# Re-pipelining of the q/k/v stage of the ViT tower over ACT, DVE, PE and Pool, with earlier h0 and chunk loads

A Trainium2 kernel in raw Bass, reviewed for correctness before it was run.

## The reference

~~~python
import numpy as np
import jax
import jax.numpy as jnp
def _softmax(x, axis=-1):
    return jax.nn.softmax(x, axis=axis)
def _gelu(x):
    return jax.nn.gelu(x, approximate=True)
def _silu(x):
    return jax.nn.silu(x)
def _sigmoid(x):
    return jax.nn.sigmoid(x)
def _layernorm(x, axis=-1, eps=1e-05):
    m = jnp.mean(x, axis=axis, keepdims=True)
    v = jnp.var(x, axis=axis, keepdims=True)
    return (x - m) / jnp.sqrt(v + eps)
def _scatter_add(tgt, idx, src, axis=0):
    return tgt.at[idx].add(src)
def _segment_sum(src, seg, n):
    return jax.ops.segment_sum(src, seg, n)
kernel_name = 'mk_vit_tower_d1_tok_img1024_r4_ce68cd'
def setup_inputs(seed: int=0):
    np.random.seed(seed)
    _w = jnp.asarray
    def _rec_inputs():
        import jax
        import jax.numpy as jnp
        _rk = jax.random.key(seed)
        x = -0.00150118 + 0.499729 * jax.random.normal(jax.random.fold_in(_rk, 1), (16, 256, 64, 2), jnp.float32)
        return x
    x = _rec_inputs()
    def _L0_tok_setup():
        import jax, jax.numpy as jnp
        import numpy as np
        import math
        H = 256
        N = 64
        CH = 1
        SEQ_L = 256
        key = jax.random.key(seed)
        k1, k2, k3, k4 = jax.random.split(key, 4)
        log_dt = jax.random.uniform(k1, (H,), dtype=jnp.float32, minval=math.log(0.001), maxval=math.log(0.1))
        inv_A_real = jnp.log(0.5 * jnp.ones((H, N), jnp.float32)) + 0.1 * jax.random.normal(k2, (H, N), dtype=jnp.float32)
        A_imag = jnp.broadcast_to(math.pi * jnp.arange(N, dtype=jnp.float32), (H, N)).copy()
        B_ri = jax.random.normal(k3, (H, N, 2), dtype=jnp.float32) * 0.5
        C_ri = jax.random.normal(k4, (CH, H, N, 2), dtype=jnp.float32) * 0.5
        return {'log_dt': log_dt, 'inv_A_real': inv_A_real, 'A_imag': A_imag, 'B_ri': B_ri, 'C_ri': C_ri, 'L': SEQ_L}
    _L0_tok_all = _L0_tok_setup()
    _L0_tok_in = {k: v for k, v in _L0_tok_all.items() if k in ('log_dt', 'inv_A_real', 'A_imag', 'B_ri')}
    del _L0_tok_all
    def _L0_attn_setup():
        import jax, jax.numpy as jnp
        import numpy as np
        DIM = 256
        HEADS = 16
        HIDDEN = 1024
        EPS_ATTN = 1e-06
        EPS_LN = 1e-05
        def layer_norm(x, g, b):
            mu = jnp.mean(x, axis=-1, keepdims=True)
            var = jnp.var(x, axis=-1, keepdims=True)
            return (x - mu) * jax.lax.rsqrt(var + EPS_LN) * g + b
        key = jax.random.key(seed)
        ks = jax.random.split(key, 8)
        s = 0.02
        return {'x': jax.random.normal(ks[0], (4, 1024, DIM), jnp.float32), 'norm1_g': jnp.ones((DIM,), jnp.float32), 'norm1_b': jnp.zeros((DIM,), jnp.float32), 'qkv_w': jax.random.normal(ks[1], (3 * DIM, DIM), jnp.float32) * s, 'proj_w': jax.random.normal(ks[2], (DIM, DIM), jnp.float32) * s, 'proj_b': jnp.zeros((DIM,), jnp.float32), 'norm2_g': jnp.ones((DIM,), jnp.float32), 'norm2_b': jnp.zeros((DIM,), jnp.float32), 'fc1_w': jax.random.normal(ks[3], (HIDDEN, DIM), jnp.float32) * s, 'fc1_b': jnp.zeros((HIDDEN,), jnp.float32), 'fc2_w': jax.random.normal(ks[4], (DIM, HIDDEN), jnp.float32) * s, 'fc2_b': jnp.zeros((DIM,), jnp.float32)}
    _L0_attn_all = _L0_attn_setup()
    _L0_attn_in = {k: v for k, v in _L0_attn_all.items() if k in ('norm1_g', 'norm1_b', 'qkv_w', 'proj_w', 'proj_b', 'norm2_g', 'norm2_b', 'fc1_w', 'fc1_b', 'fc2_w', 'fc2_b')}
    del _L0_attn_all
    def _L0_ffn_setup():
        import jax, jax.numpy as jnp
        import numpy as np
        D_MODEL = 256
        DEPTH = 8
        M = 2 ** DEPTH
        N_INTERNAL = M - 1
        B, T = (8, 1024)
        def _leaf_probs(gate):
            BT = gate.shape[0]
            lp = jnp.ones((BT, M), dtype=gate.dtype)
            for level in range(DEPTH):
                n = 2 ** level
                half = M // (2 * n)
                g = gate[:, n - 1:2 * n - 1]
                f = jnp.stack([1.0 - g, g], axis=-1)
                f = jnp.broadcast_to(f[..., None], (BT, n, 2, half))
                lp = lp * f.reshape(BT, M)
            return lp
        key = jax.random.key(seed)
        ks = jax.random.split(key, 7)
        x = jax.random.normal(ks[0], (B, T, D_MODEL), dtype=jnp.float32)
        Wq = jax.random.normal(ks[1], (D_MODEL, D_MODEL), dtype=jnp.float32) * 0.02
        routers = jax.random.normal(ks[2], (N_INTERNAL, D_MODEL), dtype=jnp.float32) * 0.02
        leaf_keys = jax.random.normal(ks[3], (M, D_MODEL), dtype=jnp.float32) * 0.02
        leaf_values = jax.random.normal(ks[4], (M, D_MODEL), dtype=jnp.float32) * 0.02
        Wout_w = jax.random.normal(ks[5], (D_MODEL, D_MODEL), dtype=jnp.float32) * 0.02
        Wout_b = jax.random.normal(ks[6], (D_MODEL,), dtype=jnp.float32) * 0.02
        return {'x': x, 'Wq': Wq, 'routers': routers, 'leaf_keys': leaf_keys, 'leaf_values': leaf_values, 'Wout_w': Wout_w, 'Wout_b': Wout_b}
    _L0_ffn_all = _L0_ffn_setup()
    _L0_ffn_in = {k: v for k, v in _L0_ffn_all.items() if k in ('Wq', 'routers', 'leaf_keys', 'leaf_values', 'Wout_w', 'Wout_b')}
    del _L0_ffn_all
    return {'x': x, 'L0_tok_log_dt': _L0_tok_in['log_dt'], 'L0_tok_inv_A_real': _L0_tok_in['inv_A_real'], 'L0_tok_A_imag': _L0_tok_in['A_imag'], 'L0_tok_B_ri': _L0_tok_in['B_ri'], 'L0_attn_norm1_g': _L0_attn_in['norm1_g'], 'L0_attn_norm1_b': _L0_attn_in['norm1_b'], 'L0_attn_qkv_w': _L0_attn_in['qkv_w'], 'L0_attn_proj_w': _L0_attn_in['proj_w'], 'L0_attn_proj_b': _L0_attn_in['proj_b'], 'L0_attn_norm2_g': _L0_attn_in['norm2_g'], 'L0_attn_norm2_b': _L0_attn_in['norm2_b'], 'L0_attn_fc1_w': _L0_attn_in['fc1_w'], 'L0_attn_fc1_b': _L0_attn_in['fc1_b'], 'L0_attn_fc2_w': _L0_attn_in['fc2_w'], 'L0_attn_fc2_b': _L0_attn_in['fc2_b'], 'L0_ffn_Wq': _L0_ffn_in['Wq'], 'L0_ffn_routers': _L0_ffn_in['routers'], 'L0_ffn_leaf_keys': _L0_ffn_in['leaf_keys'], 'L0_ffn_leaf_values': _L0_ffn_in['leaf_values'], 'L0_ffn_Wout_w': _L0_ffn_in['Wout_w'], 'L0_ffn_Wout_b': _L0_ffn_in['Wout_b']}
def reference(x, L0_tok_log_dt, L0_tok_inv_A_real, L0_tok_A_imag, L0_tok_B_ri, L0_attn_norm1_g, L0_attn_norm1_b, L0_attn_qkv_w, L0_attn_proj_w, L0_attn_proj_b, L0_attn_norm2_g, L0_attn_norm2_b, L0_attn_fc1_w, L0_attn_fc1_b, L0_attn_fc2_w, L0_attn_fc2_b, L0_ffn_Wq, L0_ffn_routers, L0_ffn_leaf_keys, L0_ffn_leaf_values, L0_ffn_Wout_w, L0_ffn_Wout_b):
    import jax
    import jax.numpy as jnp
    def _L0_tok_ref(log_dt, inv_A_real, A_imag, B_ri, C_ri, L):
        import jax, jax.numpy as jnp
        import numpy as np
        import math
        H = 256
        N = 64
        CH = 1
        SEQ_L = 256
        dt = jnp.exp(log_dt)
        A = -jnp.exp(inv_A_real) + 1j * A_imag
        B = B_ri[..., 0] + 1j * B_ri[..., 1]
        C = C_ri[..., 0] + 1j * C_ri[..., 1]
        dtA = A * dt[:, None]
        dA = (1.0 + dtA / 2) / (1.0 - dtA / 2)
        C_term = C * B[None]
        log_dA = jnp.log(dA)
        V = jnp.exp(log_dA[:, :, None] * jnp.arange(L))
        K = 2.0 * jnp.einsum('chn,hnl->chl', C_term, V).real
        return K.astype(jnp.float32)
    def _L0_attn_ref(x, norm1_g, norm1_b, qkv_w, proj_w, proj_b, norm2_g, norm2_b, fc1_w, fc1_b, fc2_w, fc2_b):
        import jax, jax.numpy as jnp
        import numpy as np
        DIM = 256
        HEADS = 16
        HIDDEN = 1024
        EPS_ATTN = 1e-06
        EPS_LN = 1e-05
        def layer_norm(x, g, b):
            mu = jnp.mean(x, axis=-1, keepdims=True)
            var = jnp.var(x, axis=-1, keepdims=True)
            return (x - mu) * jax.lax.rsqrt(var + EPS_LN) * g + b
        B, N, C = x.shape
        H = HEADS
        d = C // H
        h = layer_norm(x, norm1_g, norm1_b)
        qkv = jnp.einsum('bnc,oc->bno', h, qkv_w)
        qkv = qkv.reshape(B, N, 3, H, d)
        q = jnp.transpose(qkv[:, :, 0], (0, 2, 1, 3))
        k = jnp.transpose(qkv[:, :, 1], (0, 2, 1, 3))
        v = jnp.transpose(qkv[:, :, 2], (0, 2, 1, 3))
        q = jax.nn.elu(q) + 1.0
        k = jax.nn.elu(k) + 1.0
        kv = jnp.einsum('bhnd,bhne->bhde', k, v)
        ksum = jnp.sum(k, axis=2)
        z = 1.0 / (jnp.einsum('bhnd,bhd->bhn', q, ksum) + EPS_ATTN)
        attn_out = jnp.einsum('bhnd,bhde->bhne', q, kv) * z[..., None]
        attn_out = jnp.transpose(attn_out, (0, 2, 1, 3)).reshape(B, N, C)
        attn_out = jnp.einsum('bnc,oc->bno', attn_out, proj_w) + proj_b
        x = x + attn_out
        h = layer_norm(x, norm2_g, norm2_b)
        h = jax.nn.gelu(jnp.einsum('bnc,hc->bnh', h, fc1_w) + fc1_b, approximate=False)
        h = jnp.einsum('bnh,ch->bnc', h, fc2_w) + fc2_b
        return x + h
    def _L0_ffn_ref(x, Wq, routers, leaf_keys, leaf_values, Wout_w, Wout_b):
        import jax, jax.numpy as jnp
        import numpy as np
        D_MODEL = 256
        DEPTH = 8
        M = 2 ** DEPTH
        N_INTERNAL = M - 1
        B, T = (8, 1024)
        def _leaf_probs(gate):
            BT = gate.shape[0]
            lp = jnp.ones((BT, M), dtype=gate.dtype)
            for level in range(DEPTH):
                n = 2 ** level
                half = M // (2 * n)
                g = gate[:, n - 1:2 * n - 1]
                f = jnp.stack([1.0 - g, g], axis=-1)
                f = jnp.broadcast_to(f[..., None], (BT, n, 2, half))
                lp = lp * f.reshape(BT, M)
            return lp
        Bv, Tv, d = x.shape
        q = jnp.einsum('btd,ed->bte', x, Wq)
        q_flat = q.reshape(Bv * Tv, d)
        gate = jax.nn.sigmoid(q_flat @ routers.T)
        leaf_prob = _leaf_probs(gate)
        ret = (leaf_prob @ leaf_values).reshape(Bv, Tv, d)
        return jnp.einsum('btd,ed->bte', ret, Wout_w) + Wout_b
    h = _L0_tok_ref(L0_tok_log_dt, L0_tok_inv_A_real, L0_tok_A_imag, L0_tok_B_ri, x, 256)
    h = h + _L0_attn_ref(_layernorm(h, axis=-1), L0_attn_norm1_g, L0_attn_norm1_b, L0_attn_qkv_w, L0_attn_proj_w, L0_attn_proj_b, L0_attn_norm2_g, L0_attn_norm2_b, L0_attn_fc1_w, L0_attn_fc1_b, L0_attn_fc2_w, L0_attn_fc2_b)
    h = h + _L0_ffn_ref(_layernorm(h, axis=-1), L0_ffn_Wq, L0_ffn_routers, L0_ffn_leaf_keys, L0_ffn_leaf_values, L0_ffn_Wout_w, L0_ffn_Wout_b)
    return h
_drawn_inputs = setup_inputs
def setup_inputs(seed=0):
    import zlib
    import numpy as np
    out = dict(_drawn_inputs(seed))
    spreads = {'L0_attn_norm1_g': (1.0, 0.6),
     'L0_attn_norm1_b': (0.0, 0.8),
     'L0_attn_proj_b': (0.0, 0.409),
     'L0_attn_norm2_g': (1.0, 0.6),
     'L0_attn_norm2_b': (0.0, 2.0),
     'L0_attn_fc1_b': (0.0, 0.8),
     'L0_attn_fc2_b': (0.0, 0.403)}
    factors = {'L0_attn_qkv_w': 8.0,
     'L0_attn_proj_w': 8.0,
     'L0_ffn_Wq': 8.0,
     'L0_ffn_routers': 8.0,
     'L0_ffn_leaf_values': 8.0,
     'L0_ffn_Wout_w': 8.0,
     'L0_ffn_Wout_b': 21.6,
     'L0_tok_inv_A_real': 2.674}
    for name, (base, spread) in spreads.items():
        noise = np.random.default_rng([zlib.crc32(name.encode()), seed]).standard_normal(out[name].shape)
        drawn = base * np.exp(spread * noise) if base else spread * noise
        out[name] = jnp.asarray(drawn.astype(out[name].dtype))
    for name, factor in factors.items():
        out[name] = (out[name] * factor).astype(out[name].dtype)
    return out
~~~

## The kernel before

This version passed the check below.

Parts that the change does not touch are left out, as marked.

~~~python
from contextlib import ExitStack
import concourse.bass as bass
from concourse import mybir
ALU = mybir.AluOpType
ACT = mybir.ActivationFunctionType
F32 = mybir.dt.float32
F32R = mybir.dt.float32r
P = 128
B, H, N, L = 16, 256, 64, 256
D = L
KD = D // P
HALVES = H // P
EPS = 1e-5
EPS_ATTN = 1e-6
NE = 8
NA = P // NE
CH = 16
SUB = 8
CHUNKS = H // CH
PAIRS = CHUNKS // 2
LOGS = 8
HEADS, HD = 16, 16
HPB = P // HD
QW = P + HPB
HID = 1024
JH = HID // P
TT = 4
GT = TT * P
GROUPS = B * H // GT
CQ = B // TT
LEVELS = 8
LEAVES = 256
DVE_U = 17
DVE_POWERS = DVE_U + 4 * (LOGS - 1)
DVE_TABLES = DVE_POWERS + 2 + 3 * 6 + 3
DVE_BCOL = DVE_TABLES + 5
DVE_QKV = DVE_BCOL + KD
DVE_ALL = DVE_QKV + 2
DVE_ROUT = DVE_ALL + 1
DVE_FC1 = DVE_ROUT + 1 + KD
DVE_W2 = DVE_FC1 + 3 + 2 * KD
POOL_TABLES = 16
CREDIT = 64
def vit_tower(nc, logdt, inv_ar, a_im, b_ri, c_ri, n1g, n1b, qkvT, projT, proj_b, n2g, n2b, fc1T, fc1_b,
              fc2T, fc2_b, wq, routersT, leafT, woutT, wout_b, consts, out):
    with ExitStack() as ctx:
# ... lines 47 to 56 left out
        def ps(name, shape):
            return ctx.enter_context(nc.psum_tensor(name, shape, F32))
        sems = []
        paces = ctx.enter_context(nc.semaphore("paces"))
        def sem(name):
            s = ctx.enter_context(nc.semaphore(name))
# ... lines 63 to 80 left out
        X = sb("X", [P, H, NA])
# ... lines 82 to 97 left out
        Y = sb("Y", [P, H, NE])
# ... lines 99 to 114 left out
        W = sb("W", [P, 2, 2, CH, B, 2])
# ... lines 116 to 179 left out
        PS = ps("PS", [P, 8, 512])
        def bank(b, w=512):
            return PS[:, b, 0:w]
        h0s = nc.dram_tensor("h0_scratch", [H, B, 2, P], F32, kind="Internal").ap()
        qs = nc.dram_tensor("q_scratch", [KD, P, HALVES, B * P], F32, kind="Internal").ap()
# ... lines 185 to 198 left out
        qst = [lsem(f"qst{i}") for i in range(KD)]
        kvmm, kvact, kdone = lsem("kvmm"), lsem("kvact"), lsem("kdone")
        ksmm, ksum0, ksum1 = lsem("ksmm"), lsem("ksum0"), lsem("ksum1")
        qfd = lsem("qfd")
        attmm, attdone, attT, attTh, attTl = (lsem(x) for x in ("attmm", "attdone", "attT", "attTh", "attTl"))
# ... lines 204 to 214 left out
        def three(pe, dst, ah, al, bh, bl, start, stop, **kw):
            pe.matmul(dst, ah, bh, start=start, stop=False, **kw)
            pe.matmul(dst, al, bh, start=False, stop=False, **kw)
            return pe.matmul(dst, ah, bl, start=False, stop=stop, **kw)
        @block.sync
        def _(sp):
# ... lines 221 to 232 left out
            for s in sems:
                sp.sem_inc(s, CREDIT)
            def load_c(it, par):
                n = 2 * it + par
                sp.wait_ge(c2done, CREDIT + 2 * (n - 1))
                sp.dma_start(craw[:, par, 0, :, :], c_ri[:, :, bass.ds(n * CH, CH), :].rearrange(
                    "r n h c -> (r n) h c")).then_inc(cld[par], 16)
                for r in range(2):
                    sp.dma_start(craw[r * N:(r + 1) * N, par, 1, :, :],
                                 c_ri[1 - r, :, bass.ds(n * CH, CH), :]).then_inc(cld[par], 16)
            def load_h0(half):
                for par in range(2):
                    sp.wait_ge(h0st[par], CREDIT + 16 * (PAIRS // 2) * (half + 1))
                for cq in range(CQ):
                    sp.dma_start(h0[:, half, cq * TT:(cq + 1) * TT, :],
                                 h0s[half * P:(half + 1) * P, cq * TT:(cq + 1) * TT].rearrange(
                                     "h c b a -> h c (b a)")).then_inc(h0ld, 16)
            with sp.Fori(0, PAIRS // 2 + 1) as it:
                for par in range(2):
                    load_c(it, par)
            sp.wait_ge(dve_set, DVE_ALL)
            sp.wait_ge(pe_set, 2)
            for dst, src in ((fc1raw, fc1T), (fc2raw, fc2T), (projraw, projT), (wqraw, wq),
                             (leafraw, leafT), (woutraw, woutT)):
                sp.dma_start(dst[:, :, :], src.rearrange("(k p) o -> p k o", p=P)).then_inc(ld_w2, 16)
            sp.dma_start(routraw[:, :, 0:LEAVES - 1], routersT.rearrange("(k p) o -> p k o", p=P)).then_inc(
                ld_w2, 16)
            load_h0(0)
            with sp.Fori(PAIRS // 2 + 1, PAIRS) as it:
                for par in range(2):
                    load_c(it, par)
            load_h0(1)
            sp.wait_ge(dve_set, DVE_W2)
            sp.wait_ge(act_set, 11)
            for dst, src in ((pbias, proj_b), (fc2bias, fc2_b), (woutbias, wout_b)):
                sp.dma_start(dst[:, :], src.unsqueeze(0).to_broadcast([P, D])).then_inc(ld_bias, 16)
            def load_q(g):
                sp.wait_ge(attmm, CREDIT + g)
                for k in range(KD):
                    sp.dma_start(qf[:, k, :, :].rearrange("p (h x) t -> p h (x t)", h=HALVES),
                                 qs[k, :, :, bass.ds(g * 2 * P, 2 * P)]).then_inc(qfd, 16)
# ... lines 274 to 278 left out
            for k in range(KD):
                sp.wait_ge(qst[k], CREDIT + 16 * (CQ + 1))
            load_q(0)
            load_q(1)
            for k in range(KD):
                sp.wait_ge(qst[k], CREDIT + 16 * GROUPS)
            load_q(2)
            with sp.Fori(2, GROUPS - 1) as g:
                load_q(g + 1)
                store_out(g - 2)
# ... lines 289 to 293 left out
        def _(pool):
# ... lines 295 to 315 left out
            assert count[0] == POOL_TABLES, count[0]
            def rotate(it, par):
                n = 2 * it + par
                pool.wait_ge(c2done, CREDIT + 2 * (n + 1))
# ... lines 320 to 334 left out
            def scales(half, cq):
                u = half * CQ + cq
                pool.wait_ge(st1, CREDIT + 8 * (u + 1))
                pool.wait_ge(xh1, CREDIT + 6 * u)
                k = CREDIT + 7 * u
                v = mv1[:, :, 1]
                apart(pool)
                pool.tensor_scalar(pst1[:, 0, :], v, EPS, None, ALU.add).then_inc(r1done, 1)
                pool.wait_ge(r1done, k + 1)
                pool.tensor_tensor(pst1[:, 1, :], pst1[:, 0, :], halfpow[:, :], ALU.pow).then_inc(r1done, 1)
# ... lines 345 to 347 left out
                pool.tensor_tensor(pst1[:, 3, :], pst1[:, 2, :], pst1[:, 1, :], ALU.mult).then_inc(r1done, 1)
                pool.wait_ge(r1done, k + 4)
                apart(pool)
                pool.tensor_scalar(pst1[:, 4, :], pst1[:, 3, :], EPS, None, ALU.add).then_inc(r1done, 1)
                pool.wait_ge(r1done, k + 5)
                pool.tensor_tensor(pst1[:, 5, :], pst1[:, 4, :], halfpow[:, :], ALU.pow).then_inc(r1done, 1)
                pool.wait_ge(r1done, k + 6)
                pool.tensor_tensor(pst1[:, 6, :], pst1[:, 5, :], pst1[:, 1, :], ALU.mult).then_inc(r1done, 1)
            pool.wait_ge(dve_set, DVE_POWERS)
            with pool.Fori(0, PAIRS // 2) as it:
                for par in range(2):
                    rotate(it, par)
            scales(0, 0)
            with pool.Fori(PAIRS // 2, PAIRS - 1) as it:
                rotate(it, 0)
                scales(0, it - PAIRS // 2 + 1)
                rotate(it, 1)
            for par in range(2):
                rotate(PAIRS - 1, par)
            with pool.Fori(0, CQ) as cq:
                scales(1, cq)
            pool.wait_ge(ld_bias, 16 * 3)
            for k in range(KD):
                pool.wait_ge(qst[k], CREDIT + 16 * GROUPS)
            def rows(bias):
                return bias[:, :].unsqueeze(1).to_broadcast([P, TT, D])
            def add_proj_bias(g):
                pool.wait_ge(x1done, CREDIT + 4 * (g + 1))
                pool.tensor_tensor(x1[:, :, :], x1[:, :, :], rows(pbias), ALU.add).then_inc(x1b, 1)
            def rstd(g, stats, per, mv, pst, used, uses, done):
                pool.wait_ge(stats, CREDIT + per * (g + 1))
                pool.wait_ge(used, CREDIT + uses * g)
                apart(pool)
                pool.tensor_scalar(pst[:, 0, :], mv[:, :, 1], EPS, None, ALU.add).then_inc(done, 1)
                pool.wait_ge(done, CREDIT + 2 * g + 1)
                pool.tensor_tensor(pst[:, 1, :], pst[:, 0, :], halfpow[:, :], ALU.pow).then_inc(done, 1)
# ... lines 384 to 398 left out
            def turn(it, a, m):
# ... lines 400 to 403 left out
                if m:
                    rstd(it - 1, h1done, 10, mv4, pst4, x4done, 4, v4done)
                    out_bias(it - 1)
            turn(0, True, False)
            turn(1, True, True)
            with pool.Fori(2, GROUPS) as it:
                turn(it, True, True)
            turn(GROUPS, False, True)
        @block.scalar
        def _(act):
            act.wait_ge(ld_tab, 16 * 9)
            act.activation(base[:, 0, :], ldt[:, :], ACT.Exp).then_inc(act_tab, 1)
            act.activation(base[:, 1, :], iar[:, :], ACT.Exp).then_inc(act_tab, 1)
            def operands(it, par):
                n = 2 * it + par
                act.wait_ge(cld[par], CREDIT + 48 * (it + 1))
                act.wait_ge(tokmm, CREDIT + 2 * (n - 1))
                act.activation(W[:, par, 0, :, :, 0], craw[:, par, 0, :, :], ACT.Copy).then_inc(c2done, 1)
                act.activation(W[:, par, 1, :, :, 0], craw[:, par, 1, :, :], ACT.Copy, scale=sgn[:, 0:1]).then_inc(
                    c2done, 1)
            def token_out(it, par):
                n = 2 * it + par
                act.wait_ge(tokmm, CREDIT + 2 * (n + 1))
                act.wait_ge(h0st[par], CREDIT + 16 * it)
                act.activation(tokev[:, par, :, :], bank(par), ACT.Copy).then_inc(tokout, 1)
            def y_high(half, cq):
                u = half * CQ + cq
                act.wait_ge(yT, CREDIT + u + 1)
                act.wait_ge(kvmm, CREDIT + TT * u)
                for k in range(KD):
                    act.activation(yh[:, k, :], bank(2 + k), ACT.Copy).then_inc(yhd, 1)
            def q_parts(half, cq):
                u = half * CQ + cq
                for o in range(KD):
                    act.wait_ge(qmm, CREDIT + KD * u + o + 1)
                    act.wait_ge(qst[o], CREDIT + 16 * u)
                    act.activation(qe[:, o, :], bank(4 + o), ACT.Exp, bias=qbias[:, o:o + 1]).then_inc(qact, 1)
                    act.activation(qr[:, o, :], bank(4 + o), ACT.Relu, bias=qbias[:, o:o + 1]).then_inc(qact, 1)
            def kv_parts(half, cq):
                u = half * CQ + cq
                for t in range(TT):
                    b = (6, 4, 5, 6)[t]
                    act.wait_ge(kvmm, CREDIT + TT * u + t + 1)
                    act.wait_ge(kdone, CREDIT + TT * u + t - 1)
                    act.wait_ge(ksmm, CREDIT + TT * u + t - 1)
                    act.activation(ke[:, t % 2, :], PS[:, b, 0:D], ACT.Exp).then_inc(kvact, 1)
                    act.activation(kr[:, t % 2, :], PS[:, b, 0:D], ACT.Relu).then_inc(kvact, 1)
                    act.activation(vt[:, t % 2, :, 0:P], PS[:, b, D:2 * D].rearrange("p (k c) -> p k c", k=KD),
                                   ACT.Copy).then_inc(kvact, 1)
            def store_h0(it, par):
                n = 2 * it + par
                act.wait_ge(tokout, CREDIT + n + 1)
                act.dma_start(h0s[bass.ds(n * CH, CH)].rearrange("(g f) c b a -> (f c b) g a", f=4),
                              tokev[:, par, :, :]).then_inc(h0st[par], 16)
            def store_q(half, cq):
                u = half * CQ + cq
                for k in range(KD):
                    act.wait_ge(qdone, CREDIT + KD * u + k + 1)
                    act.dma_start(qs[k, :, half, bass.ds(cq * GT, GT)], qe[:, k, :]).then_inc(qst[k], 16)
            act.wait_ge(dve_set, DVE_POWERS)
            operands(0, 0)
            with act.Fori(0, PAIRS // 2) as it:
                operands(it, 1)
                token_out(it, 0)
                store_h0(it, 0)
                operands(it + 1, 0)
                token_out(it, 1)
                store_h0(it, 1)
            act.wait_ge(dve_set, DVE_QKV)
            act.activation(qkvh[:, :, :], qkvraw[:, :, :], ACT.Copy).then_inc(act_set, 1)
            act.activation(kvbh[:, :], PS[0:N, 6, :], ACT.Copy).then_inc(act_set, 1)
            act.activation(kvb[0:32, :], PS[0:32, 6, :], ACT.Copy).then_inc(act_set, 1)
            act.activation(qbias[:, :], PS[:, 7, 0:KD], ACT.Copy).then_inc(act_set, 1)
            act.wait_ge(act_set, 4)
            def both(it, more):
                cq = it - PAIRS // 2
                operands(it, 1)
                y_high(0, cq)
                token_out(it, 0)
                store_h0(it, 0)
                if more:
                    operands(it + 1, 0)
                q_parts(0, cq)
                token_out(it, 1)
                store_h0(it, 1)
                store_q(0, cq)
                kv_parts(0, cq)
            with act.Fori(PAIRS // 2, PAIRS - 1) as it:
                both(it, True)
            both(PAIRS - 1, False)
            act.wait_ge(dve_set, DVE_FC1)
            act.wait_ge(tokmm, CREDIT + 2 * CHUNKS)
            act.wait_ge(vdone, CREDIT + 4 * CHUNKS)
            act.activation(fc1h[:, :, :], fc1raw[:, :, :], ACT.Copy).then_inc(act_set, 1)
            act.activation(fc2h[:, :, :], fc2raw[:, :, :], ACT.Copy).then_inc(act_set, 1)
            act.activation(projh[:, :, :], projraw[:, :, :], ACT.Copy).then_inc(act_set, 1)
            act.wait_ge(pe_set, 5)
            for k in range(KD):
                act.activation(gateh[:, k, :], PS[:, 4 + k, 0:LEAVES], ACT.Copy).then_inc(act_set, 1)
            for k in range(KD):
                act.activation(leafh[:, k, :], PS[:, 6 + k, 0:D], ACT.Copy, scale=2.0 ** -LEVELS).then_inc(
                    act_set, 1)
            with act.Fori(0, CQ) as cq:
                y_high(1, cq)
                q_parts(1, cq)
                store_q(1, cq)
                kv_parts(1, cq)
            for k in range(KD):
                act.wait_ge(qst[k], CREDIT + 16 * GROUPS)
            def high(dst, b, made, g, used, uses, done):
                act.wait_ge(made, CREDIT + g + 1)
                act.wait_ge(used, CREDIT + uses)
                for k in range(KD):
                    act.activation(dst(k), bank(b + k), ACT.Copy).then_inc(done, 1)
            def gelu(g, j):
                n = JH * g + j
                act.wait_ge(f1mm, CREDIT + n + 1)
                act.wait_ge(gldone, CREDIT + n - 1)
                act.activation(gf[:, j % 2, :], bank(j % 2), ACT.Gelu, bias=fc1bias[:, j:j + 1]).then_inc(gact, 1)
                act.wait_ge(gact, CREDIT + 2 * n + 1)
                act.wait_ge(f2mm, CREDIT + n - 1)
                act.activation(gh[:, j % 2, :], gf[:, j % 2, :], ACT.Copy).then_inc(gact, 1)
            def turn(it, a, m, f):
                par = it % 2
# ... lines 528 to 532 left out
                if a:
                    high(lambda k: aTh[:, k, :], 4, attT, it, prmm, it, attTh)
                mlp(2)
                if f:
                    high(lambda k: x4Th[:, k, :], 6, x4T, it - 2, gtmm, it - 2, x4Thd)
                mlp(3)
                if f:
# ... lines 540 to 546 left out
                if a:
                    high(lambda k: x2Th[:, bass.ds(par, 1), k, :].rearrange("p o t -> p (o t)"), 4, x2T, it,
                         f1mm, JH * (it - 1), x2Thd)
                mlp(6)
                if f:
                    high(lambda k: lTh[:, k, :], 6, lT, it - 2, lvmm, it - 2, lThd)
                mlp(7)
            turn(0, True, False, False)
            turn(1, True, True, False)
            with act.Fori(2, GROUPS) as it:
                turn(it, True, True, True)
            turn(GROUPS, False, True, True)
            turn(GROUPS + 1, False, False, True)
        @block.vector
        def _(dve):
# ... lines 562 to 610 left out
            assert count[0] == DVE_TABLES, count[0]
            def products(it, par):
                for s in range(2):
                    q = 2 * (2 * it + par) + s
# ... lines 615 to 622 left out
            def norm1_stats(half, cq):
                u = half * CQ + cq
                dve.wait_ge(xh1, CREDIT + 6 * u)
                for t in range(TT):
# ... lines 627 to 629 left out
                for t in range(TT):
                    dve.bn_aggr(mv1[:, t, :], bst1[:, t, :]).then_inc(st1, 1)
            def norm1_apply(half, cq):
                u = half * CQ + cq
                dve.wait_ge(st1, CREDIT + 8 * (u + 1))
                dve.wait_ge(r1done, CREDIT + 7 * (u + 1))
# ... lines 636 to 640 left out
                dve.tensor_copy(mr[:, 1, half, bass.ds(cq * TT, TT)], pst1[:, 1, :]).then_inc(xh1, 1)
            def y_low(half, cq):
                u = half * CQ + cq
                dve.wait_ge(kvmm, CREDIT + TT * u)
                for k in range(KD):
                    dve.wait_ge(yhd, CREDIT + KD * u + k + 1)
                    dve.tensor_tensor(yl[:, k, :], bank(2 + k), yh[:, k, :].bitcast(F32),
                                      ALU.subtract).then_inc(yld, 1)
            def q_elu(half, cq):
                u = half * CQ + cq
                for o in range(KD):
                    dve.wait_ge(qact, CREDIT + 2 * (KD * u + o + 1))
                    dve.scalar_tensor_tensor(qe[:, o, :], qe[:, o, :], 1.0, qr[:, o, :], ALU.min,
                                             ALU.add).then_inc(qdone, 1)
            def k_elu(half, cq, t):
                n = TT * (half * CQ + cq) + t
                dve.wait_ge(kvact, CREDIT + 3 * n + 2)
                dve.wait_ge(ksmm, CREDIT + n - 1)
                dve.scalar_tensor_tensor(kt[:, t % 2, :], ke[:, t % 2, :], 1.0, kr[:, t % 2, :], ALU.min,
                                         ALU.add).then_inc(kdone, 1)
            def kv_sum(half, cq, t):
                n = TT * (half * CQ + cq) + t
                c = TT * cq + t
                raw = kvraw[:, bass.ds(c, 1), :, :].rearrange("p o k x -> p (o k) x")
                new = PS[:, 7, 0:KD * (P + 1)].rearrange("p (k x) -> p k x", k=KD)
                dve.wait_ge(ksmm, CREDIT + n + 1)
                if half == 0:
                    dve.tensor_copy(raw, new).then_inc(ksum0, 1)
                    return
                k = CREDIT + 3 * c
                dve.wait_ge(ksum1, k)
                dve.tensor_tensor(kvs[:, :, :], new, raw, ALU.add).then_inc(ksum1, 1)
                dve.wait_ge(ksum1, k + 1)
                m = kvm[:, bass.ds(c, 1), :, :].rearrange("p o k x -> p (o k) x")
                dve.tensor_tensor(m[:, :, 0:P], kvs[:, :, 0:P], mask.unsqueeze(1).to_broadcast([P, KD, P]),
                                  ALU.mult).then_inc(ksum1, 1)
                dve.tensor_tensor(m[:, :, P:QW], kvs[:, :, P:P + 1].to_broadcast([P, KD, HPB]),
                                  mask8.unsqueeze(1).to_broadcast([P, KD, HPB]), ALU.mult).then_inc(ksum1, 1)
            def keys(half, cq, more):
                for t in range(TT):
                    k_elu(half, cq, t)
                    if t == 0 and more:
                        norm1_apply(half, cq + 1)
                    if t:
                        kv_sum(half, cq, t - 1)
                kv_sum(half, cq, TT - 1)
            dve.wait_ge(pool_set, POOL_TABLES)
            with dve.Fori(0, PAIRS // 2) as it:
                for par in range(2):
                    products(it, par)
            dve.wait_ge(ld_const, 16 * 6)
            dve.wait_ge(ld_qkv, 16)
            link(dve.memset(bcol[:, :, :], 0.0))
            link(dve.tensor_copy(bcol[:, :, 0], nrm[:, 1, :]))
            link(dve.tensor_copy(bcol[:, :, 32], nrm[:, 1, :]))
            link(dve.tensor_copy(onesr[:, :], ones[0:N, :]))
            link(dve.tensor_copy(vt[:, :, :, P], ones[:, 0:2 * KD].rearrange("p (a k) -> p a k", a=2)))
            assert count[0] == DVE_BCOL
            dve.wait_ge(pe_set, 2)
            for k in range(KD):
                link(dve.tensor_scalar(qkvraw[:, k, :], qkvraw[:, k, :], nrm[:, 0, k:k + 1], None, ALU.mult))
            assert count[0] == DVE_QKV
            dve.wait_ge(act_set, 4)
            tt(qkvl[:, :, :], qkvraw[:, :, :], qkvh[:, :, :].bitcast(F32), ALU.subtract)
            tt(kvb[32:N, :], PS[32:N, 6, :], kvbh[32:N, :].bitcast(F32), ALU.subtract)
            assert count[0] == DVE_ALL
            dve.wait_ge(h0ld, 16 * CQ)
            norm1_stats(0, 0)
            norm1_apply(0, 0)
            def both(it, more):
                cq = it - PAIRS // 2
                products(it, 0)
                y_low(0, cq)
                if more:
                    norm1_stats(0, cq + 1)
                q_elu(0, cq)
                products(it, 1)
                keys(0, cq, more)
            with dve.Fori(PAIRS // 2, PAIRS - 1) as it:
                both(it, True)
            both(PAIRS - 1, False)
            dve.wait_ge(ksum0, CREDIT + B)
            dve.wait_ge(ld_w2, 16 * 7)
            link(dve.memset(routraw[:, :, LEAVES - 1:LEAVES], 0.0))
            assert count[0] == DVE_ROUT
            dve.wait_ge(pe_set, 3)
            tt(fc1bias[:, :], fc1bias[:, :], PS[:, 0, 0:JH], ALU.add)
            for k in range(KD):
                link(dve.tensor_scalar(fc1raw[:, k, :], fc1raw[:, k, :], nrm[:, 2, k:k + 1], None, ALU.mult))
            assert count[0] == DVE_FC1
            dve.wait_ge(act_set, 7)
            tt(fc1l[:, :, :], fc1raw[:, :, :], fc1h[:, :, :].bitcast(F32), ALU.subtract)
            tt(fc2l[:, :, :], fc2raw[:, :, :], fc2h[:, :, :].bitcast(F32), ALU.subtract)
            tt(projl[:, :, :], projraw[:, :, :], projh[:, :, :].bitcast(F32), ALU.subtract)
            dve.wait_ge(act_set, 11)
            for k in range(KD):
                tt(gatel[:, k, :], PS[:, 4 + k, 0:LEAVES], gateh[:, k, :].bitcast(F32), ALU.subtract)
            for k in range(KD):
                link(dve.scalar_tensor_tensor(leafl[:, k, :], PS[:, 6 + k, 0:D], 2.0 ** -LEVELS,
                                              leafh[:, k, :].bitcast(F32), ALU.mult, ALU.subtract))
            assert count[0] == DVE_W2, count[0]
            dve.wait_ge(h0ld, 2 * 16 * CQ)
            norm1_stats(1, 0)
            norm1_apply(1, 0)
            def second(cq, more):
                y_low(1, cq)
                if more:
                    norm1_stats(1, cq + 1)
                q_elu(1, cq)
                keys(1, cq, more)
            with dve.Fori(0, CQ - 1) as cq:
                second(cq, True)
            second(CQ - 1, False)
            for k in range(KD):
                dve.wait_ge(qst[k], CREDIT + 16 * GROUPS)
            def one_tile(g, t):
                return h0[:, t // 2, bass.ds(2 * g + t % 2, 1), :].rearrange("p o d -> p (o d)")
            def attention(g):
                dve.wait_ge(attmm, CREDIT + g + 1)
                k = CREDIT + 7 * g
                dve.wait_ge(attdone, k)
                for b in range(3):
                    n = min(3, TT * KD - 3 * b)
                    r = PS[:, 4 + b, 0:n * QW].rearrange("p (r x) -> p r x", x=QW)
                    dve.tensor_scalar(zden[:, 3 * b:3 * b + n, :], r[:, :, P:QW], EPS_ATTN, None,
                                      ALU.add).then_inc(attdone, 1)
                dve.wait_ge(attdone, k + 3)
# ... lines 768 to 813 left out
            def gelu_low(g, j):
# ... lines 815 to 817 left out
                dve.tensor_tensor(gl[:, j % 2, :], gf[:, j % 2, :], gh[:, j % 2, :].bitcast(F32),
                                  ALU.subtract).then_inc(gldone, 1)
            def leaf_probabilities(g, first, last):
                k = CREDIT + 16 * g
                if first == 0:
                    dve.wait_ge(tree, k)
                    dve.wait_ge(thdone, CREDIT + 2 * (g + 1))
                    dve.wait_ge(lT, CREDIT + g)
                    dve.tensor_scalar(lpA[:, :, 1:2], th[:, :, 0:1], 1.0, None, ALU.add).then_inc(tree, 1)
                    dve.tensor_scalar(lpA[:, :, 0:1], th[:, :, 0:1], -1.0, 1.0, ALU.mult, ALU.add).then_inc(
                        tree, 1)
                for level in range(max(first, 1), last):
                    n = 2 ** level
                    src, dst = ((lpA, lpB), (lpB, lpA))[level % 2 == 0]
# ... lines 832 to 857 left out
            def turn(it, a, m, f):
# ... lines 859 to 882 left out
                if a:
                    low(lambda k: x2Tl[:, buf, k, :].rearrange("p o t -> p (o t)"),
                        lambda k: x2Th[:, buf, k, :].rearrange("p o t -> p (o t)"),
                        4, f1mm, JH * (it - 1), x2Thd, it, x2Tld)
                mlp(6)
                if f:
                    low(lambda k: lTl[:, k, :], lambda k: lTh[:, k, :], 6, lvmm, it - 2, lThd, it - 2, lTld)
                mlp(7)
                if f:
                    finish(it - 2)
                if m:
                    after_mlp(it - 1)
                    normalize(x4, h1, mv4, pst4, it - 1, h1done, v4done, x4T, it - 1, x4done)
            turn(0, True, False, False)
            turn(1, True, True, False)
            with dve.Fori(2, GROUPS) as it:
                turn(it, True, True, True)
            turn(GROUPS, False, True, True)
            turn(GROUPS + 1, False, False, True)
        @block.tensor
        def _(pe):
            def tokens(it, par):
                n = 2 * it + par
                pe.wait_ge(wdone, CREDIT + 6 * (n + 1))
# ... lines 907 to 923 left out
            def y_transposes(half, cq):
                u = half * CQ + cq
                pe.wait_ge(xh1, CREDIT + 6 * u + 4)
                pe.wait_ge(yld, CREDIT + KD * u)
                transposes(xh, 2, yT)
            def q_products(half, cq):
                u = half * CQ + cq
                pe.wait_ge(yld, CREDIT + KD * (u + 1))
                pe.wait_ge(yhd, CREDIT + KD * (u + 1))
                for o in range(KD):
                    pe.wait_ge(kvact, CREDIT + 3 * (TT * (u - 1) + 2 + o))
                    for k in range(KD):
                        w = slice(o * P, (o + 1) * P)
                        mm = three(pe, bank(4 + o), qkvh[:, k, w], qkvl[:, k, w], yh[:, k, :], yl[:, k, :],
                                   k == 0, k == KD - 1)
                    mm.then_inc(qmm, 1)
            def kv_products(half, cq, t):
                u = half * CQ + cq
                if t in (0, 3):
                    pe.wait_ge(kvact, CREDIT + 3 * (TT * u + (1 if t else 0)))
                else:
                    pe.wait_ge(qact, CREDIT + 2 * (KD * u + t))
                b = (6, 4, 5, 6)[t]
                pe.matmul(bank(b), onesr[:, :], kvb[:, :], start=True, stop=False)
                for k in range(KD):
                    x = slice(t * P, (t + 1) * P)
                    mm = three(pe, bank(b), yh[:, k, x], yl[:, k, x], qkvh[:, k, D:3 * D], qkvl[:, k, D:3 * D],
                               False, k == KD - 1)
                mm.then_inc(kvmm, 1)
            def kv_sums(half, cq, t):
                n = TT * (half * CQ + cq) + t
                c = TT * cq + t
                pe.wait_ge(kdone, CREDIT + n + 1)
                pe.wait_ge(kvact, CREDIT + 3 * (n + 1))
                if half == 0:
                    pe.wait_ge(ksum0, CREDIT + c)
                else:
                    pe.wait_ge(ksum1, CREDIT + 3 * c)
                for k in range(KD):
                    mm = pe.matmul(PS[:, 7, k * (P + 1):(k + 1) * (P + 1)], kt[:, t % 2, k * P:(k + 1) * P],
                                   vt[:, t % 2, k, :], start=True, stop=True)
                mm.then_inc(ksmm, 1)
            def keys(half, cq, more):
                if more:
                    y_transposes(half, cq + 1)
                for t in range(TT):
                    if t + 1 < TT:
                        kv_products(half, cq, t + 1)
                    kv_sums(half, cq, t)
            with pe.Fori(0, PAIRS // 2) as it:
                for par in range(2):
                    tokens(it, par)
            pe.wait_ge(dve_set, DVE_BCOL)
            for k in range(KD):
                mm = pe.matmul(PS[0:N, 6, :], bcol[:, k, :], qkvraw[:, k, D:3 * D], start=k == 0,
                               stop=k == KD - 1)
            mm.then_inc(pe_set, 1)
            for o in range(KD):
                for k in range(KD):
                    mm = pe.matmul(PS[:, 7, o:o + 1], qkvraw[:, k, o * P:(o + 1) * P], nrm[:, 1, k:k + 1],
                                   start=k == 0, stop=k == KD - 1)
            mm.then_inc(pe_set, 1)
            pe.wait_ge(dve_set, DVE_ALL)
            pe.wait_ge(act_set, 4)
            def both(it, more):
                cq = it - PAIRS // 2
                tokens(it, 0)
                q_products(0, cq)
                kv_products(0, cq, 0)
                tokens(it, 1)
                keys(0, cq, more)
            y_transposes(0, 0)
            with pe.Fori(PAIRS // 2, PAIRS - 1) as it:
                both(it, True)
            both(PAIRS - 1, False)
            pe.wait_ge(ksum0, CREDIT + B)
            pe.wait_ge(ld_w2, 16 * 7)
            pe.wait_ge(tokout, CREDIT + CHUNKS)
            for j in range(JH):
                for k in range(KD):
                    mm = pe.matmul(PS[:, 0, j:j + 1], fc1raw[:, k, j * P:(j + 1) * P], nrm[:, 3, k:k + 1],
                                   start=k == 0, stop=k == KD - 1)
            mm.then_inc(pe_set, 1)
            pe.wait_ge(dve_set, DVE_ROUT)
            pe.wait_ge(kvact, CREDIT + 3 * TT * CQ)
            for o in range(KD):
                for k in range(KD):
                    mm = pe.matmul(PS[:, 4 + o, 0:LEAVES], wqraw[:, k, o * P:(o + 1) * P], routraw[:, k, :],
                                   start=k == 0, stop=k == KD - 1)
            mm.then_inc(pe_set, 1)
            for o in range(KD):
                for k in range(KD):
                    mm = pe.matmul(PS[:, 6 + o, 0:D], leafraw[:, k, o * P:(o + 1) * P], woutraw[:, k, :],
                                   start=k == 0, stop=k == KD - 1)
            mm.then_inc(pe_set, 1)
            def second(cq, more):
                q_products(1, cq)
                kv_products(1, cq, 0)
                keys(1, cq, more)
            y_transposes(1, 0)
            with pe.Fori(0, CQ - 1) as cq:
                second(cq, True)
            second(CQ - 1, False)
            pe.wait_ge(dve_set, DVE_W2)
            pe.wait_ge(act_set, 11)
            def attention(g):
                pe.wait_ge(qfd, CREDIT + 32 * (g + 1))
                if type(g) is int and g == 0:
                    pe.wait_ge(ksum1, CREDIT + 3 * B)
                pe.wait_ge(x2Tld, CREDIT + KD * g)
                pe.wait_ge(outdone, CREDIT + 2 * (g - 2))
                for t in range(TT):
                    for k in range(KD):
                        r = t * KD + k
                        kv = kvm[:, bass.ds(2 * g + t % 2, 1), k, :].rearrange("p o x -> p (o x)")
                        mm = pe.matmul(PS[:, 4 + r // 3, (r % 3) * QW:(r % 3 + 1) * QW], qf[:, k, t, :], kv,
                                       start=True, stop=True)
                mm.then_inc(attmm, 1)
            def rows_out(b, ah, al, wh, wl, done):
# ... lines 1043 to 1060 left out
            def fc2(g, j):
# ... lines 1062 to 1066 left out
                for t in range(TT):
                    x = slice(t * P, (t + 1) * P)
                    mm = three(pe, PS[:, 2 + t // 2, (t % 2) * D:(t % 2 + 1) * D], gh[:, j % 2, x],
                               gl[:, j % 2, x], fc2h[:, j, :], fc2l[:, j, :], j == 0 and t % 2 == 0,
                               j == JH - 1, skip_group_check=True)
                mm.then_inc(f2mm, 1)
            def turn(it, a, m, f):
# ... lines 1074 to 1132 left out
def kernel(**inputs):
# ... lines 1134 to 1168 left out
    for name, v in laid:
        v = np.ascontiguousarray(v)
        arrays[f"in_{name}"] = v
        args.append(nc.dram_tensor(f"in_{name}", v.shape, mybir.dt.from_np(v.dtype), kind="ExternalInput").ap())
    out = nc.dram_tensor("out_tokens", (B, H, D), F32, kind="ExternalOutput").ap()
# ... lines 1174 to 1177 left out
~~~

## The change

The change software-pipelines the first-normalisation and q/k/v stage, so that group cq+1's transposes, high/low splits and q products are made while group cq's keys are still being summed. ACT's k/v evacuations become one call per tile, interleaved with token evacuations and stores, and PE issues three k/v products before the token matmuls. SP loads the first half of h0 and chunks 10 and 11 ahead of the second-stage weights, and Pool makes one more rotation ahead of each of the first half's `scales` calls. In the second half, PE may refill bank 7 as soon as DVE has read it, without waiting for the masking that follows.

~~~diff
--- before.py
+++ after.py
@@ -249,17 +249,19 @@
                                      "h c b a -> h c (b a)")).then_inc(h0ld, 16)
             with sp.Fori(0, PAIRS // 2 + 1) as it:
                 for par in range(2):
                     load_c(it, par)
+            load_h0(0)
+            for par in range(2):
+                load_c(PAIRS // 2 + 1, par)
             sp.wait_ge(dve_set, DVE_ALL)
             sp.wait_ge(pe_set, 2)
             for dst, src in ((fc1raw, fc1T), (fc2raw, fc2T), (projraw, projT), (wqraw, wq),
                              (leafraw, leafT), (woutraw, woutT)):
                 sp.dma_start(dst[:, :, :], src.rearrange("(k p) o -> p k o", p=P)).then_inc(ld_w2, 16)
             sp.dma_start(routraw[:, :, 0:LEAVES - 1], routersT.rearrange("(k p) o -> p k o", p=P)).then_inc(
                 ld_w2, 16)
-            load_h0(0)
-            with sp.Fori(PAIRS // 2 + 1, PAIRS) as it:
+            with sp.Fori(PAIRS // 2 + 2, PAIRS) as it:
                 for par in range(2):
                     load_c(it, par)
             load_h0(1)
             sp.wait_ge(dve_set, DVE_W2)
@@ -356,15 +358,15 @@
             pool.wait_ge(dve_set, DVE_POWERS)
             with pool.Fori(0, PAIRS // 2) as it:
                 for par in range(2):
                     rotate(it, par)
+            rotate(PAIRS // 2, 0)
             scales(0, 0)
             with pool.Fori(PAIRS // 2, PAIRS - 1) as it:
-                rotate(it, 0)
+                rotate(it, 1)
                 scales(0, it - PAIRS // 2 + 1)
-                rotate(it, 1)
-            for par in range(2):
-                rotate(PAIRS - 1, par)
+                rotate(it + 1, 0)
+            rotate(PAIRS - 1, 1)
             with pool.Fori(0, CQ) as cq:
                 scales(1, cq)
             pool.wait_ge(ld_bias, 16 * 3)
             for k in range(KD):
@@ -438,19 +440,18 @@
                     act.wait_ge(qmm, CREDIT + KD * u + o + 1)
                     act.wait_ge(qst[o], CREDIT + 16 * u)
                     act.activation(qe[:, o, :], bank(4 + o), ACT.Exp, bias=qbias[:, o:o + 1]).then_inc(qact, 1)
                     act.activation(qr[:, o, :], bank(4 + o), ACT.Relu, bias=qbias[:, o:o + 1]).then_inc(qact, 1)
-            def kv_parts(half, cq):
+            def kv_parts(half, cq, t):
                 u = half * CQ + cq
-                for t in range(TT):
-                    b = (6, 4, 5, 6)[t]
-                    act.wait_ge(kvmm, CREDIT + TT * u + t + 1)
-                    act.wait_ge(kdone, CREDIT + TT * u + t - 1)
-                    act.wait_ge(ksmm, CREDIT + TT * u + t - 1)
-                    act.activation(ke[:, t % 2, :], PS[:, b, 0:D], ACT.Exp).then_inc(kvact, 1)
-                    act.activation(kr[:, t % 2, :], PS[:, b, 0:D], ACT.Relu).then_inc(kvact, 1)
-                    act.activation(vt[:, t % 2, :, 0:P], PS[:, b, D:2 * D].rearrange("p (k c) -> p k c", k=KD),
-                                   ACT.Copy).then_inc(kvact, 1)
+                b = (6, 4, 5, 6)[t]
+                act.wait_ge(kvmm, CREDIT + TT * u + t + 1)
+                act.wait_ge(kdone, CREDIT + TT * u + t - 1)
+                act.wait_ge(ksmm, CREDIT + TT * u + t - 1)
+                act.activation(ke[:, t % 2, :], PS[:, b, 0:D], ACT.Exp).then_inc(kvact, 1)
+                act.activation(kr[:, t % 2, :], PS[:, b, 0:D], ACT.Relu).then_inc(kvact, 1)
+                act.activation(vt[:, t % 2, :, 0:P], PS[:, b, D:2 * D].rearrange("p (k c) -> p k c", k=KD),
+                               ACT.Copy).then_inc(kvact, 1)
             def store_h0(it, par):
                 n = 2 * it + par
                 act.wait_ge(tokout, CREDIT + n + 1)
                 act.dma_start(h0s[bass.ds(n * CH, CH)].rearrange("(g f) c b a -> (f c b) g a", f=4),
@@ -477,18 +478,22 @@
             act.wait_ge(act_set, 4)
             def both(it, more):
                 cq = it - PAIRS // 2
                 operands(it, 1)
-                y_high(0, cq)
+                q_parts(0, cq)
+                kv_parts(0, cq, 0)
+                store_q(0, cq)
+                kv_parts(0, cq, 1)
                 token_out(it, 0)
                 store_h0(it, 0)
+                kv_parts(0, cq, 2)
                 if more:
                     operands(it + 1, 0)
-                q_parts(0, cq)
+                    y_high(0, cq + 1)
+                kv_parts(0, cq, 3)
                 token_out(it, 1)
                 store_h0(it, 1)
-                store_q(0, cq)
-                kv_parts(0, cq)
+            y_high(0, 0)
             with act.Fori(PAIRS // 2, PAIRS - 1) as it:
                 both(it, True)
             both(PAIRS - 1, False)
             act.wait_ge(dve_set, DVE_FC1)
@@ -502,13 +507,21 @@
                 act.activation(gateh[:, k, :], PS[:, 4 + k, 0:LEAVES], ACT.Copy).then_inc(act_set, 1)
             for k in range(KD):
                 act.activation(leafh[:, k, :], PS[:, 6 + k, 0:D], ACT.Copy, scale=2.0 ** -LEVELS).then_inc(
                     act_set, 1)
-            with act.Fori(0, CQ) as cq:
-                y_high(1, cq)
+            def second(cq, more):
                 q_parts(1, cq)
+                kv_parts(1, cq, 0)
                 store_q(1, cq)
-                kv_parts(1, cq)
+                kv_parts(1, cq, 1)
+                kv_parts(1, cq, 2)
+                if more:
+                    y_high(1, cq + 1)
+                kv_parts(1, cq, 3)
+            y_high(1, 0)
+            with act.Fori(0, CQ - 1) as cq:
+                second(cq, True)
+            second(CQ - 1, False)
             for k in range(KD):
                 act.wait_ge(qst[k], CREDIT + 16 * GROUPS)
             def high(dst, b, made, g, used, uses, done):
                 act.wait_ge(made, CREDIT + g + 1)
@@ -675,16 +688,22 @@
                 dve.tensor_tensor(m[:, :, 0:P], kvs[:, :, 0:P], mask.unsqueeze(1).to_broadcast([P, KD, P]),
                                   ALU.mult).then_inc(ksum1, 1)
                 dve.tensor_tensor(m[:, :, P:QW], kvs[:, :, P:P + 1].to_broadcast([P, KD, HPB]),
                                   mask8.unsqueeze(1).to_broadcast([P, KD, HPB]), ALU.mult).then_inc(ksum1, 1)
-            def keys(half, cq, more):
-                for t in range(TT):
-                    k_elu(half, cq, t)
-                    if t == 0 and more:
-                        norm1_apply(half, cq + 1)
-                    if t:
-                        kv_sum(half, cq, t - 1)
-                kv_sum(half, cq, TT - 1)
+            def keys(half, cq, more, between):
+                k_elu(half, cq, 0)
+                if more:
+                    norm1_apply(half, cq + 1)
+                k_elu(half, cq, 1)
+                kv_sum(half, cq, 0)
+                between()
+                if more:
+                    y_low(half, cq + 1)
+                k_elu(half, cq, 2)
+                kv_sum(half, cq, 1)
+                k_elu(half, cq, 3)
+                kv_sum(half, cq, 2)
+                kv_sum(half, cq, 3)
             dve.wait_ge(pool_set, POOL_TABLES)
             with dve.Fori(0, PAIRS // 2) as it:
                 for par in range(2):
                     products(it, par)
@@ -709,14 +728,13 @@
             norm1_apply(0, 0)
             def both(it, more):
                 cq = it - PAIRS // 2
                 products(it, 0)
-                y_low(0, cq)
+                q_elu(0, cq)
                 if more:
                     norm1_stats(0, cq + 1)
-                q_elu(0, cq)
-                products(it, 1)
-                keys(0, cq, more)
+                keys(0, cq, more, lambda: products(it, 1))
+            y_low(0, 0)
             with dve.Fori(PAIRS // 2, PAIRS - 1) as it:
                 both(it, True)
             both(PAIRS - 1, False)
             dve.wait_ge(ksum0, CREDIT + B)
@@ -742,13 +760,13 @@
             dve.wait_ge(h0ld, 2 * 16 * CQ)
             norm1_stats(1, 0)
             norm1_apply(1, 0)
             def second(cq, more):
-                y_low(1, cq)
                 if more:
                     norm1_stats(1, cq + 1)
                 q_elu(1, cq)
-                keys(1, cq, more)
+                keys(1, cq, more, lambda: None)
+            y_low(1, 0)
             with dve.Fori(0, CQ - 1) as cq:
                 second(cq, True)
             second(CQ - 1, False)
             for k in range(KD):
@@ -957,20 +975,27 @@
                 pe.wait_ge(kvact, CREDIT + 3 * (n + 1))
                 if half == 0:
                     pe.wait_ge(ksum0, CREDIT + c)
                 else:
-                    pe.wait_ge(ksum1, CREDIT + 3 * c)
+                    pe.wait_ge(ksum1, CREDIT + 3 * c - 2)
                 for k in range(KD):
                     mm = pe.matmul(PS[:, 7, k * (P + 1):(k + 1) * (P + 1)], kt[:, t % 2, k * P:(k + 1) * P],
                                    vt[:, t % 2, k, :], start=True, stop=True)
                 mm.then_inc(ksmm, 1)
-            def keys(half, cq, more):
+            def keys(half, cq, more, first, then):
+                for t in range(3):
+                    kv_products(half, cq, t)
+                first()
                 if more:
                     y_transposes(half, cq + 1)
-                for t in range(TT):
-                    if t + 1 < TT:
-                        kv_products(half, cq, t + 1)
-                    kv_sums(half, cq, t)
+                kv_sums(half, cq, 0)
+                kv_products(half, cq, 3)
+                then()
+                kv_sums(half, cq, 1)
+                kv_sums(half, cq, 2)
+                if more:
+                    q_products(half, cq + 1)
+                kv_sums(half, cq, 3)
             with pe.Fori(0, PAIRS // 2) as it:
                 for par in range(2):
                     tokens(it, par)
             pe.wait_ge(dve_set, DVE_BCOL)
@@ -986,14 +1011,11 @@
             pe.wait_ge(dve_set, DVE_ALL)
             pe.wait_ge(act_set, 4)
             def both(it, more):
                 cq = it - PAIRS // 2
-                tokens(it, 0)
-                q_products(0, cq)
-                kv_products(0, cq, 0)
-                tokens(it, 1)
-                keys(0, cq, more)
+                keys(0, cq, more, lambda: tokens(it, 0), lambda: tokens(it, 1))
             y_transposes(0, 0)
+            q_products(0, 0)
             with pe.Fori(PAIRS // 2, PAIRS - 1) as it:
                 both(it, True)
             both(PAIRS - 1, False)
             pe.wait_ge(ksum0, CREDIT + B)
@@ -1016,12 +1038,11 @@
                     mm = pe.matmul(PS[:, 6 + o, 0:D], leafraw[:, k, o * P:(o + 1) * P], woutraw[:, k, :],
                                    start=k == 0, stop=k == KD - 1)
             mm.then_inc(pe_set, 1)
             def second(cq, more):
-                q_products(1, cq)
-                kv_products(1, cq, 0)
-                keys(1, cq, more)
+                keys(1, cq, more, lambda: None, lambda: None)
             y_transposes(1, 0)
+            q_products(1, 0)
             with pe.Fori(0, CQ - 1) as cq:
                 second(cq, True)
             second(CQ - 1, False)
             pe.wait_ge(dve_set, DVE_W2)
~~~

## The check

The check is the build for the chip, then a run in the instruction-level simulator with its race detector on. The run must end, and the outputs must be finite and agree with the reference within bounds. The ways it can end:

A. it passes
B. a data race: two accesses to the same memory (SBUF, PSUM or DRAM) that nothing orders, a PSUM bank conflict among them
C. a semaphore race: a wait that different increments can meet, or an increment or clear that is not ordered with a wait and can change what the wait sees
D. deadlock or hang: instructions wait on each other for ever, whether the build finds the cycle, the simulator stops, or the run times out
E. NaN or inf turns up in an output or on the way
F. wrong values: finite, but they differ from the reference by more than the check allows
G. a read of memory that was never written or still holds another tile's data, or an access out of bounds
H. the build refuses the kernel: no space, an operand or instruction that the hardware rules do not allow, or a check of the builder such as low-precision accumulation
I. the chip stops the program with an error

## The review, before the run

Notation: u = half·CQ + cq, and all counts are above CREDIT.

**Trip counts.** SP loads chunks 0–9, then 10 and 11, then `Fori(PAIRS // 2 + 2, PAIRS)` loads 12–15, so each chunk is loaded once. Pool rotates 0–7, 8, then (9,10), (11,12), (13,14), then 15. `scales(0, ·)` runs for 0, then 1–3. `y_high`, `y_low`, `y_transposes` and `q_products` each run once before the loop and then under `more`, which is four times per half.

**yh and yl (single buffers).** PE reads them in `q_products(u)` and four `kv_products(u)`. Both writers for u+1 wait `kvmm >= TT*(u+1)`, which includes the delayed t=3 product. Safe.

**Banks 2/3.** Transposes for u+1 wait `yld >= KD*(u+1)`. `y_low` follows `yhd`, so both readers are done.

**Banks 4/5.** `q_products(u+1)` waits `kvact >= 3*(4u+2+o)`. That is 3(4u+2) for bank 4 (t=1) and 3(4u+3) for bank 5 (t=2), exactly the evacuations of those banks. `kv_products` 1 and 2 wait on `qact` for the same banks.

**Bank 6.** t=0 waits 12u and t=3 waits 3(4u+1). Both match.

**Bank 7, the loosened wait.** `ksum1 >= 3c-2` equals 3(c-1)+1, the first DVE operation of tile c-1, the only one that reads PSUM. DVE waits `ksum1 >= 3c` before each tile, so no other increment reaches that value. The masking reads `kvs` in SBUF, and DVE waits before overwriting it. At c=0 the wait is CREDIT-2. The earlier leaf use of banks 6/7 is ordered through `xh1` and `yld`.

**ke, kr, kt, vt.** The two-deep waits on `kdone` and `ksmm` (n-1) are unchanged.

**qe and qr.** `qst[o] >= 16*u` still covers the previous store, and `qdone` precedes that store.

**xh, mv1, pst1.** `norm1_apply(u+1)` follows `y_low(u)` in DVE order, which implies the transposes of xh finished. The other two keep their `xh1` waits.

**Deadlock, prologue.** SP `load_h0(0)` needs stores of chunks 0–7, all in ACT's first loop. `rotate(4, 0)` needs `operands(4, 0)`, also in that loop, from chunk 8 loaded before `load_h0(0)`. Then scales, `norm1_apply`, transposes, `y_high`, `y_low` and `q_products` follow in order. `load_c(5, 1)` needs `operands(4, 1)`, which ACT issues after `y_high(0, 0)`. SP has already issued h0, so no cycle forms.

**Deadlock, steady state.**
- ACT `kv_parts(2)` needs `kv_sums(0)`, behind `tokens(it,0)` and the next transposes on PE.
- Those need `norm1_apply(u+1)`, hence Pool's `rotate(it,1)` then `scales`. The rotate's visible wait is `operands(it,1)`, first in ACT's trip.
- `products(it,1)` follows `kv_sum(0)`. PE reaches `kv_sums(0)` before `tokens(it,1)`.
- `y_high(u+1)` needs `kv_products(3)`, which waits only `kvact >= 3(4u+1)`.
- `k_elu(2)` follows `y_low(u+1)`. The `kv_parts(3)` wait is `ksmm >= 4u+2`, met by `kv_sums(1)`, so `k_elu(3)` and `kv_sums(3)` complete.
- `operands(it+1,0)` for it=5 needs `load_c(6,0)`, gated by `c2done` of chunk 10 from it=4.

The second half has the same chain without tokens.

**DRAM.** `load_h0(0)` reads rows 0–127 while later stores write rows 128 and up. `load_q(0)` still waits for five q stores per k.

**Numerics.** The arithmetic, operands and accumulation groups are the same; only their order in time moves. In the q/k/v stage each PSUM group opens and closes without another group in its bank.

**Least trust.** `load_h0(0)` no longer follows `dve_set >= DVE_ALL` and `pe_set >= 2`. If h0 shared bytes with the raw QKV weights, this would race; the allocation is not shown. Those waits fit the weight loads that follow them, and h0's real producers are gated by `h0st`. Second is the unseen body of `rotate`: a wait there on the same chunk's products would close a cycle with `scales`. Its visible wait and `wdone` use suggest it depends only on W.

A 0.86, B 0.04, C 0.01, D 0.05, E 0.005, F 0.015, G 0.01, H 0.005, I 0.005

Forecast: A

## The result

The version passed the check.

## Which parts matter

Each of these was run through the same check:

- the change without its part at lines 253 to 261 (from `sp.wait_ge(dve_set, DVE_ALL)`) of the kernel before: passed the check

## Why

The version passed. The only other run restores SP's old order of loads and passes too. So the early `load_h0(0)` and the early `load_c(PAIRS // 2 + 1, par)` are not needed for a correct result, and they broke nothing the check sees. No other part was run with a piece left out, so the rest of this account comes from the code.

Below, u = half·CQ + cq, and counts are above CREDIT.

**SP order.** `load_h0(0)` stands before the loads of chunks 10 and 11, in the changed code and in the restored order alike. The load of chunk 11 waits `c2done >= 20`, which `operands(4, 1)` supplies. On ACT that call stands after `y_high(0, 0)`, which waits for the transposes of normalised h0. With chunk 11 before `load_h0(0)`, SP would wait on ACT while ACT waited on h0 through DVE and PE. That is a deadlock (not run).

**Single yh and yl.** Group u+1 overwrites both while PE still has work on group u. `act.wait_ge(kvmm, CREDIT + TT * u)` and the same wait in `y_low` hold both writers until all four k/v products of the earlier group are done. PE therefore has to issue `kv_products(half, cq, 3)` before `q_products(half, cq + 1)`, and it does. In the opposite order PE's q products would stand before its fourth k/v product. They would wait for `yhd`, while ACT waited for the count only that later product supplies (not run).

**Position of `y_low`.** On DVE, `y_low(half, cq + 1)` stands before `kv_sum(half, cq, 3)`. On PE, `q_products(half, cq + 1)` stands before `kv_sums(half, cq, 3)`. PE waits for `yld`, and DVE supplies it before it needs the last sum. If `y_low` stood after `kv_sum(half, cq, 3)`, DVE would wait for `ksmm` from behind the blocked q products (not run).

**Banks 4 to 6.** `pe.wait_ge(kvact, CREDIT + 3 * (TT * (u - 1) + 2 + o))` gives 3(4u+2) and 3(4u+3) when called for u+1. These are exactly the evacuations of tile 1 from bank 4 and of tile 2 from bank 5. In bank 6 the fourth tile waits 3(4u+1), the evacuation of tile 0.

**Bank 7.** `ksum1 >= 3 * c - 2` is 3(c-1)+1, the add that reads PSUM for tile c-1. The two multiplications after it read `kvs` in SBUF. `dve.wait_ge(ksum1, k)` before the add and `dve.wait_ge(ksum1, k + 1)` after it order DVE's accesses to `kvs`; after the credit only these three DVE instructions raise `ksum1`, in order, so no other increment meets PE's wait. A wait of `3 * c - 3` would let PE overwrite bank 7 under that add. For tiles 1 to 3 of a group `kdone` would not help, because there `k_elu` for a tile precedes `kv_sum` of the tile before it on DVE (not run).

**Pool.** In a trip, `rotate(it, 1)` now precedes the scales. Its visible wait needs `operands(it, 1)`, the first call of ACT's trip, so this wait does not hold the scales behind later ACT work. On DVE, in the first half, the statistics for group u+1 follow `q_elu`, and the apply follows `k_elu(half, cq, 0)`, both of which wait for ACT. The extra `rotate(PAIRS // 2, 0)` needs `operands(4, 0)`, issued in the last trip of ACT's first loop.

**Not settled.** Most of the bodies of `products`, `tokens` and `rotate` is left out, as are most of the SBUF allocations. For those the pass is the evidence. No timing is shown, so nothing here says whether the new order is faster.

## On a chip

The Trainium skill, page "ScalarE: Activation LUTs", measures `exp` off by up to 165 ULP for inputs in [1, 2), and nothing shown compares chip and simulator here. The orderings of the PSUM banks rest on the code's semaphores. The Trainium skill, page "PSUM — Partial Sum Buffer", says that two engines meeting in one bank and quadrant raise an error on the chip and can return wrong data.

## The review in hindsight

The forecast was right. What decided it was turning each wait into a number and matching it to one instruction. Bank 7 was closed by "equals 3(c-1)+1, the first DVE operation of tile c-1, the only one that reads PSUM". Banks 4 and 5 were closed by 3(4u+2) and 3(4u+3). The prologue step "SP has already issued h0, so no cycle forms" found the order that matters on SP, the one that the run with SP's part left out also keeps.

One step in the deadlock trace is short: "so `k_elu(3)` and `kv_sums(3)` complete". On PE `q_products(half, cq + 1)` stands between `kv_sums(half, cq, 2)` and `kv_sums(half, cq, 3)`, so the chain also needs `yhd` and `yld` of the next group. Both are supplied, since `y_high` waits for the transposes and the fourth k/v product, both issued on PE before `q_products(half, cq + 1)`, and `y_low` stands before `kv_sum(half, cq, 3)`. The review has these pieces on other lines but does not join them there.

Its least-trusted place, h0 sharing bytes with the raw QKV weights, did not fail: the early load passed with the race detector on.

## What to carry to other kernels

When a loop is re-pipelined across engines, write each engine's new instruction order side by side, including prologue and last trip, follow every wait to the instruction that meets it, and check that no chain of waits comes back to where it began. When a wait is loosened, name the one instruction whose increment it now stands for and confirm that it is the last one to touch the shared bank. For a single buffer refilled one group ahead, make sure the refill waits for the last reader of the old group to complete, and that this reader is issued before the first instruction that needs the new contents.
